# First full version of a pre-norm graph-attention layer on five hand-synchronised engines: layer norm, split-fp16 projection, factored softmax weights and neighbour sums

A Trainium2 kernel in raw Bass, reviewed for correctness before it was run.

## The reference

~~~python
import numpy as np
import jax
import jax.numpy as jnp
def _softmax(x, axis=-1):
    return jax.nn.softmax(x, axis=axis)
def _gelu(x):
    return jax.nn.gelu(x, approximate=True)
def _silu(x):
    return jax.nn.silu(x)
def _sigmoid(x):
    return jax.nn.sigmoid(x)
def _layernorm(x, axis=-1, eps=1e-05):
    m = jnp.mean(x, axis=axis, keepdims=True)
    v = jnp.var(x, axis=axis, keepdims=True)
    return (x - m) / jnp.sqrt(v + eps)
def _scatter_add(tgt, idx, src, axis=0):
    return tgt.at[idx].add(src)
def _segment_sum(src, seg, n):
    return jax.ops.segment_sum(src, seg, n)
kernel_name = 'mk_adj_preln_d1_adj_r2_539ac5'
def setup_inputs(seed: int=0):
    np.random.seed(seed)
    _w = jnp.asarray
    def _rec_inputs():
        import jax
        import jax.numpy as jnp
        _gk = jax.random.key(seed)
        x = -0.0002928 + 1 * jax.random.normal(jax.random.fold_in(_gk, 1), (4096, 256), jnp.float32)
        _a = jax.random.bernoulli(jax.random.fold_in(_gk, 2), 0.00390625, (4096, 4096))
        adj = _a.astype(jnp.int32)
        return (x, adj)
    x, adj = _rec_inputs()
    def _L0_gnn_setup():
        import jax, jax.numpy as jnp
        import numpy as np
        N = 4096
        IN_F = 256
        OUT_F = 256
        ALPHA = 0.2
        NEG_INF = -9000000000000000.0
        key = jax.random.key(seed)
        k1, k2, k3, k4, k5 = jax.random.split(key, 5)
        x = jax.random.normal(k1, (N, IN_F), dtype=jnp.float32)
        adj = jax.random.randint(k2, (N, N), 0, 2, dtype=jnp.int32)
        W = jax.random.normal(k3, (OUT_F, IN_F), dtype=jnp.float32) / np.sqrt(IN_F)
        a1 = jax.random.normal(k4, (OUT_F,), dtype=jnp.float32) / np.sqrt(2 * OUT_F)
        a2 = jax.random.normal(k5, (OUT_F,), dtype=jnp.float32) / np.sqrt(2 * OUT_F)
        return {'x': x, 'adj': adj, 'W': W, 'a1': a1, 'a2': a2}
    _L0_gnn_all = _L0_gnn_setup()
    _L0_gnn_in = {k: v for k, v in _L0_gnn_all.items() if k in ('W', 'a1', 'a2')}
    del _L0_gnn_all
    return {'x': x, 'adj': adj, 'L0_gnn_W': _L0_gnn_in['W'], 'L0_gnn_a1': _L0_gnn_in['a1'], 'L0_gnn_a2': _L0_gnn_in['a2']}
def reference(x, adj, L0_gnn_W, L0_gnn_a1, L0_gnn_a2):
    import jax
    import jax.numpy as jnp
    def _L0_gnn_ref(x, adj, W, a1, a2):
        import jax, jax.numpy as jnp
        import numpy as np
        N = 4096
        IN_F = 256
        OUT_F = 256
        ALPHA = 0.2
        NEG_INF = -9000000000000000.0
        h = x @ W.T
        src = h @ a1
        dst = h @ a2
        e = jax.nn.leaky_relu(src[:, None] + dst[None, :], negative_slope=ALPHA)
        e = jnp.where(adj == 0, jnp.float32(NEG_INF), e)
        attention = jax.nn.softmax(e, axis=1)
        h_prime = attention @ h
        return h_prime
    h = jnp.maximum(_layernorm(x, axis=-1), 0.0)
    x = x + _L0_gnn_ref(h, adj, L0_gnn_W, L0_gnn_a1, L0_gnn_a2)
    return x
_drawn_inputs = setup_inputs
def setup_inputs(seed=0):
    import zlib
    import numpy as np
    out = dict(_drawn_inputs(seed))
    spreads = {}
    factors = {'L0_gnn_a1': 4.192}
    for name, (base, spread) in spreads.items():
        noise = np.random.default_rng([zlib.crc32(name.encode()), seed]).standard_normal(out[name].shape)
        drawn = base * np.exp(spread * noise) if base else spread * noise
        out[name] = jnp.asarray(drawn.astype(out[name].dtype))
    for name, factor in factors.items():
        out[name] = (out[name] * factor).astype(out[name].dtype)
    return out
~~~

## The kernel

A first version; none has passed the check yet.

The kernel computes x + GAT(relu(layernorm(x))) with hand-written semaphores. Exponentials are factored so that each edge weight is one max against a row factor and one min against the 0/1 adjacency, with the remaining per-source factor folded into the values. Every large matmul is split into fp16 high and low parts to keep near-fp32 accuracy at fp16 speed. A narrow first group of four row blocks also builds the value splits and the broadcast row-factor table, and four groups of seven blocks then reuse them.

~~~python
import concourse.bass as bass
from concourse import mybir
from contextlib import ExitStack
def gat_layer(nc, x, adj_t, w, w_t, a1, a2, out):
    fp32, fp16, u32 = mybir.dt.float32, mybir.dt.float16, mybir.dt.uint32
    ALU, ACT, AX = mybir.AluOpType, mybir.ActivationFunctionType, mybir.AxisListType
    P = 128
    N, F = x.shape
    T = N // P
    KC = F // P
    FW = F + 2
    FD = F + 1
    EPS = 1e-5
    RB0 = 4
    RB = 7
    NG = (T - RB0) // RB
    assert RB0 + NG * RB == T
    W0, WG = RB0 * P, RB * P
    U = 8
    Q = T // U
    R = 4
    XB = 4
    CW = 512
    CB = CW // P
    HN_UP = 2.0 ** 11
    W_UP = 2.0 ** 15
    P_UP = 2.0 ** 15
    V_DOWN = 2.0 ** -15
    B_UP = 2.0 ** 14
    DEN_OVER_NUM = B_UP * V_DOWN / (HN_UP * W_UP * V_DOWN * V_DOWN)
    ctx = ExitStack()
    with ctx:
        def sb(name, shape, dt=fp32):
            return ctx.enter_context(nc.sbuf_tensor(name, shape, dt))
        def sem(name):
            return ctx.enter_context(nc.semaphore(name))
        x_sb = sb("x_sb", [P, T, F])
        h_sb = sb("h_sb", [P, T, FW])
        v_sb = sb("v_sb", [P, T, 2, F + 2], fp16)
        c_row = sb("c_row", [P, N])
        c_row0 = sb("c_row0", [P, W0])
        adj_sb = sb("adj_sb", [P, U, WG], u32)
        p_sb = sb("p_sb", [P, R, WG])
        p_hi = sb("p_hi", [P, R, WG], fp16)
        p_lo = sb("p_lo", [P, R, WG], fp16)
        out_sb = sb("out_sb", [P, RB, F])
        ident = sb("ident", [P, P])
        ones = sb("ones", [P, P])
        w_nat = sb("w_nat", [P, KC, F])
        w_f = sb("w_f", [P, KC, FW])
        w_hi = sb("w_hi", [P, KC, FW], fp16)
        w_lo = sb("w_lo", [P, KC, FW], fp16)
        a_sb = sb("a_sb", [P, KC, 2])
        squares = sb("squares", [P, KC, F])
        sumsq = sb("sumsq", [P, 2])
        norms = sb("norms", [P, 2])
        inv_norms = sb("inv_norms", [P, 2])
        w_scale = sb("w_scale", [P, 2])
        sd_scale = sb("sd_scale", [P, 1])
        den_scale = sb("den_scale", [P, 1])
        stats = sb("stats", [P, 2, nc.vector.BN_STATS_DIM])
        moments = sb("moments", [P, T, 2])
        eps_sb = sb("eps_sb", [P, 1])
        std = sb("std", [P, T])
        rstd = sb("rstd", [P, T])
        hn_sb = sb("hn_sb", [P, R, F])
        hnt_hi = sb("hnt_hi", [P, R, F], fp16)
        hnt_lo = sb("hnt_lo", [P, R, F], fp16)
        d_part = sb("d_part", [P, 1])
        d_one = sb("d_one", [1, 1])
        d_max = sb("d_max", [P, 1])
        t_col = sb("t_col", [P, T])
        dd_col = sb("dd_col", [P, T])
        c_col = sb("c_col", [P, T])
        g_col = sb("g_col", [P, T])
        b_col = sb("b_col", [P, T])
        bq_col = sb("bq_col", [P, T])
        diag = sb("diag", [P, CB, P])
        den = sb("den", [P, T])
        inv_den = sb("inv_den", [P, T])
        ps = ctx.enter_context(nc.psum_tensor("ps", [P, 8, 512], fp32))
        bank_w, bank_d, bank_c0 = 0, 1, 2
        bank_t, bank_h, bank_c = 4, 6, 4
        x_loaded = [sem(f"x_loaded{m}") for m in range(T // XB)]
        w_loaded = sem("w_loaded")
        adj_loaded = [sem(f"adj_loaded{u}") for u in range(U)]
        consts_ready = sem("consts_ready")
        dve_step = sem("dve_step")
        wa_done = sem("wa_done")
        sumsq_ready = sem("sumsq_ready")
        sumsq_summed = sem("sumsq_summed")
        norms_ready = sem("norms_ready")
        w_split = sem("w_split")
        moments_ready = sem("moments_ready")
        std_ready = sem("std_ready")
        hn_ready = sem("hn_ready")
        hn_turned = sem("hn_turned")
        hnt_hi_ready = sem("hnt_hi_ready")
        hnt_lo_ready = sem("hnt_lo_ready")
        h_done = sem("h_done")
        h_kept = sem("h_kept")
        d_part_ready = sem("d_part_ready")
        d_turned = sem("d_turned")
        d_one_ready = sem("d_one_ready")
        d_spread = sem("d_spread")
        t_ready = sem("t_ready")
        factors_ready = sem("factors_ready")
        b_ready = sem("b_ready")
        diag_ready = sem("diag_ready")
        c_spread = sem("c_spread")
        c_kept = sem("c_kept")
        v_hi_ready = sem("v_hi_ready")
        v_lo_ready = sem("v_lo_ready")
        weights_ready = sem("weights_ready")
        p_hi_ready = sem("p_hi_ready")
        p_lo_ready = sem("p_lo_ready")
        slot_free = sem("slot_free")
        rows_done = sem("rows_done")
        bank_free = sem("bank_free")
        out_ready = sem("out_ready")
        den_ready = sem("den_ready")
        inv_den_ready = sem("inv_den_ready")
        out_stored = [sem(f"out_stored{k}") for k in range(RB)]
        x_v = x.rearrange("(t p) f -> p t f", p=P)
        w_v = w.rearrange("(c p) k -> p c k", p=P)
        w_tv = w_t.rearrange("(c p) o -> p c o", p=P)
        out_v = out.rearrange("(t p) f -> p t f", p=P)
        edges = adj_t.bitcast(u32)
        block = ctx.enter_context(nc.Block())
        @block.sync
        def _(sp):
            sp.dma_start(x_sb[:, 0:XB, :], x_v[:, 0:XB, :]).then_inc(x_loaded[0], 16)
            sp.dma_start(w_nat[:], w_v).then_inc(w_loaded, 16)
            sp.dma_start(w_f[:, :, 0:F], w_tv).then_inc(w_loaded, 16)
            for n, a in enumerate((a1, a2)):
                sp.dma_start(a_sb[:, :, n], a.rearrange("(c p) -> p c", p=P),
                             allow_slow_non_contiguous=True).then_inc(w_loaded, 16)
            for m in range(1, T // XB):
                sp.dma_start(x_sb[:, m * XB:(m + 1) * XB, :], x_v[:, m * XB:(m + 1) * XB, :])\
                  .then_inc(x_loaded[m], 16)
            for u in range(U):
                sp.dma_start(adj_sb[:, u, 0:W0], edges[u * P:(u + 1) * P, 0:W0]).then_inc(adj_loaded[u], 16)
            with sp.Fori(1, Q) as q:
                for u in range(U):
                    sp.wait_ge(weights_ready, (q - 1) * U + (u + 1))
                    sp.dma_start(adj_sb[:, u, 0:W0], edges[bass.ds((q * U + u) * P, P), 0:W0])\
                      .then_inc(adj_loaded[u], 16)
            with sp.Fori(0, NG) as g:
                with sp.Fori(0, Q) as q:
                    for u in range(U):
                        sp.wait_ge(weights_ready, g * T + q * U + (T - U + u + 1))
                        sp.dma_start(adj_sb[:, u, :],
                                     edges[bass.ds((q * U + u) * P, P), bass.ds(g * WG + W0, WG)])\
                          .then_inc(adj_loaded[u], 16)
        @block.gpsimd
        def _(pool):
            nc.gpsimd.memset(ones[:], 1.0).then_inc(consts_ready, 1)
            nc.gpsimd.memset(eps_sb[:], EPS / HN_UP ** 2).then_inc(consts_ready, 1)
            pool.wait_ge(consts_ready, 2)
            nc.gpsimd.affine_select(out=ident[:], in_=ones[:], compare_op=ALU.is_equal, fill=0.0,
                                    base=0, pattern=[[-1, P]], channel_multiplier=1).then_inc(consts_ready, 1)
            for k in range(RB0):
                pool.wait_ge(out_ready, k + 1)
                pool.dma_start(out_v[:, k, :], out_sb[:, k, :]).then_inc(out_stored[k], 16)
            with pool.Fori(0, NG) as g:
                for k in range(RB):
                    pool.wait_ge(out_ready, g * RB + (RB0 + k + 1))
                    pool.dma_start(out_v[:, bass.ds(g * RB + (RB0 + k), 1), :], out_sb[:, k:k + 1, :])\
                        .then_inc(out_stored[k], 16)
            for k in range(RB):
                pool.wait_ge(out_stored[k], 16 * (NG + (k < RB0)))
        @block.scalar
        def _(act):
            act.wait_ge(sumsq_summed, 1)
            nc.scalar.activation(norms[:], ps[:, bank_w, 8:10], ACT.Sqrt).then_inc(norms_ready, 1)
            def std_of(m):
                act.wait_ge(moments_ready, (m + 1) * XB)
                nc.scalar.activation(std[:, m * XB:(m + 1) * XB], moments[:, m * XB:(m + 1) * XB, 1], ACT.Sqrt,
                                     bias=eps_sb[:, 0:1], scale=HN_UP ** -2).then_inc(std_ready, 1)
            def keep_h(t):
                act.wait_ge(h_done, t + 1)
                nc.scalar.activation(h_sb[:, t, :], ps[:, bank_h + t % 2, 0:FW], ACT.Copy).then_inc(h_kept, 1)
            act.wait_ge(consts_ready, 2)
            std_of(0)
            std_of(1)
            for t in range(T):
                act.wait_ge(hn_turned, t + 1)
                if t >= R:
                    act.wait_ge(h_done, t - R + 1)
                nc.scalar.activation(hnt_hi[:, t % R, :], ps[:, bank_t + t % 2, 0:F], ACT.Relu).then_inc(hnt_hi_ready, 1)
                if t >= 1:
                    keep_h(t - 1)
                if t % XB == XB - 1 and t // XB + 2 < T // XB:
                    std_of(t // XB + 2)
            keep_h(T - 1)
            act.wait_ge(t_ready, 1)
            nc.scalar.activation(c_col[:], t_col[:], ACT.Exp, scale=-0.8).then_inc(factors_ready, 1)
            act.wait_ge(t_ready, 2)
            nc.scalar.activation(g_col[:], dd_col[:], ACT.Exp, scale=0.8).then_inc(factors_ready, 1)
            nc.scalar.activation(b_col[:], dd_col[:], ACT.Exp, scale=0.2).then_inc(factors_ready, 1)
            act.wait_ge(c_spread, 1)
            nc.scalar.activation(c_row0[:], ps[:, bank_c0, :], ACT.Copy).then_inc(c_kept, 1)
            def split_hi(u, n, width):
                act.wait_ge(weights_ready, n + (u + 1))
                act.wait_ge(slot_free, n + (u + 1))
                nc.scalar.activation(p_hi[:, u % R, 0:width], p_sb[:, u % R, 0:width], ACT.Copy, scale=P_UP)\
                    .then_inc(p_hi_ready, 1)
            act.wait_ge(b_ready, 1)
            with act.Fori(0, Q) as q:
                for u in range(U):
                    t = q * U + u
                    nc.scalar.activation(v_sb[:, bass.ds(t, 1), 0, 0:F], h_sb[:, bass.ds(t, 1), 0:F], ACT.Copy,
                                         scale=bq_col[:, bass.ds(t, 1)]).then_inc(v_hi_ready, 1)
                    split_hi(u, q * U, W0)
                    if u % 4 == 1:
                        chunk = q * 2 + u // 4
                        act.wait_ge(c_spread, chunk + 2)
                        nc.scalar.activation(c_row[:, bass.ds(chunk * CW, CW)], ps[:, bank_c, :], ACT.Copy)\
                            .then_inc(c_kept, 1)
            with act.Fori(0, NG) as g:
                with act.Fori(0, Q) as q:
                    for u in range(U):
                        split_hi(u, g * T + q * U + T, WG)
        @block.vector
        def _(dve):
            steps = [0]
            def link(instruction):
                steps[0] += 1
                instruction.then_inc(dve_step, 1)
                dve.wait_ge(dve_step, steps[0])
            def moments_of(t):
                if t % XB == 0:
                    dve.wait_ge(x_loaded[t // XB], 16)
                link(nc.vector.bn_stats(stats[:, t % 2, :], x_sb[:, t, :]))
                nc.vector.bn_aggr(moments[:, t, :], stats[:, t % 2, :]).then_inc(moments_ready, 1)
            def rstd_of(m):
                dve.wait_ge(std_ready, m + 1)
                link(nc.vector.reciprocal(rstd[:, m * XB:(m + 1) * XB], std[:, m * XB:(m + 1) * XB]))
            def split_hn_lo(t):
                dve.wait_ge(hnt_hi_ready, t + 1)
                nc.vector.scalar_tensor_tensor(out=hnt_lo[:, t % R, :], in0=ps[:, bank_t + t % 2, 0:F], scalar=0.0,
                                               in1=hnt_hi[:, t % R, :], op0=ALU.max, op1=ALU.subtract)\
                    .then_inc(hnt_lo_ready, 1)
            for t in range(2 * XB):
                moments_of(t)
            dve.wait_ge(w_loaded, 64)
            dve.wait_ge(wa_done, 1)
            nc.vector.tensor_tensor_reduce(out=squares[:], in0=w_f[:, :, 0:F], in1=w_f[:, :, 0:F], scale=1.0, scalar=0.0,
                                           op0=ALU.mult, op1=ALU.add, accum_out=sumsq[:, 0:1])
            link(nc.vector.tensor_copy(w_f[:, :, F:FW], ps[:, bank_w, 0:2 * KC].rearrange("p (c n) -> p c n", c=KC)))
            nc.vector.tensor_tensor_reduce(out=squares[:, :, 0:2], in0=w_f[:, :, F:FW], in1=w_f[:, :, F:FW], scale=1.0,
                                           scalar=0.0, op0=ALU.mult, op1=ALU.add,
                                           accum_out=sumsq[:, 1:2]).then_inc(sumsq_ready, 1)
            dve.wait_ge(norms_ready, 1)
            link(nc.vector.tensor_scalar(norms[:], norms[:], 1e-15, None, ALU.max))
            link(nc.vector.reciprocal(inv_norms[:], norms[:]))
            link(nc.vector.tensor_scalar(w_scale[:], inv_norms[:], W_UP, None, ALU.mult))
            nc.vector.tensor_scalar(sd_scale[:], norms[:, 1:2], 1.0 / (HN_UP * W_UP), None, ALU.mult)
            link(nc.vector.tensor_scalar(den_scale[:], inv_norms[:, 0:1], 1.0 / 8.0, None, ALU.mult))
            for n, (a, b) in enumerate(((0, F), (F, FW))):
                link(nc.vector.tensor_scalar(w_hi[:, :, a:b], w_f[:, :, a:b], w_scale[:, n:n + 1], None, ALU.mult))
                last = nc.vector.scalar_tensor_tensor(out=w_lo[:, :, a:b], in0=w_f[:, :, a:b], scalar=w_scale[:, n:n + 1],
                                                      in1=w_hi[:, :, a:b], op0=ALU.mult, op1=ALU.subtract)
            last.then_inc(w_split, 1)
            rstd_of(0)
            for t in range(T):
                if t >= R:
                    dve.wait_ge(hn_turned, t - R + 1)
                nc.vector.tensor_scalar(hn_sb[:, t % R, :], x_sb[:, t, :], moments[:, t, 0:1], rstd[:, t:t + 1],
                                        ALU.subtract, ALU.mult).then_inc(hn_ready, 1)
                if t + 2 * XB < T:
                    moments_of(t + 2 * XB)
                if t >= 1:
                    split_hn_lo(t - 1)
                if t % XB == XB - 1 and t + 1 < T:
                    rstd_of(t // XB + 1)
            split_hn_lo(T - 1)
            dve.wait_ge(h_kept, T)
            link(nc.vector.tensor_reduce(d_part[:], h_sb[:, :, F + 1], AX.X, ALU.max))
            nc.vector.tensor_scalar(d_part[:], d_part[:], sd_scale[:, 0:1], None, ALU.mult).then_inc(d_part_ready, 1)
            dve.wait_ge(d_turned, 1)
            nc.vector.tensor_reduce(d_one[:], ps[0:1, bank_d, 0:P], AX.X, ALU.max).then_inc(d_one_ready, 1)
            nc.vector.tensor_scalar(t_col[:], h_sb[:, :, F], sd_scale[:, 0:1], None, ALU.mult)
            nc.vector.tensor_scalar(dd_col[:], h_sb[:, :, F + 1], sd_scale[:, 0:1], None, ALU.mult)
            dve.wait_ge(d_spread, 1)
            link(nc.vector.tensor_copy(d_max[:], ps[:, bank_d, P:P + 1]))
            nc.vector.tensor_scalar(t_col[:], t_col[:], d_max[:, 0:1], 0.0, ALU.add, ALU.max).then_inc(t_ready, 1)
            nc.vector.tensor_scalar(dd_col[:], dd_col[:], d_max[:, 0:1], None, ALU.subtract).then_inc(t_ready, 1)
            def diagonals(tiles):
                nc.vector.tensor_tensor(diag[:], ident[:, :].unsqueeze(1).to_broadcast([P, CB, P]),
                                        c_col[:, tiles].unsqueeze(2).to_broadcast([P, CB, P]), ALU.mult)\
                    .then_inc(diag_ready, 1)
            dve.wait_ge(factors_ready, 1)
            dve.wait_ge(consts_ready, 3)
            diagonals(slice(0, CB))
            dve.wait_ge(factors_ready, 3)
            nc.vector.tensor_scalar(bq_col[:], b_col[:], V_DOWN, None, ALU.mult).then_inc(b_ready, 1)
            link(nc.vector.tensor_scalar(v_sb[:, :, 0, F], b_col[:], B_UP, None, ALU.mult))
            link(nc.vector.scalar_tensor_tensor(out=v_sb[:, :, 1, F], in0=b_col[:], scalar=B_UP, in1=v_sb[:, :, 0, F],
                                                op0=ALU.mult, op1=ALU.subtract))
            def edge_weights(u, t, loads, c, width):
                dve.wait_ge(adj_loaded[u], loads)
                nc.vector.scalar_tensor_tensor(out=p_sb[:, u % R, 0:width], in0=c, scalar=g_col[:, bass.ds(t, 1)],
                                               in1=adj_sb[:, u, 0:width], op0=ALU.max, op1=ALU.min)\
                    .then_inc(weights_ready, 1)
            def split_lo(u, n, width):
                dve.wait_ge(p_hi_ready, n + (u + 1))
                nc.vector.scalar_tensor_tensor(out=p_lo[:, u % R, 0:width], in0=p_sb[:, u % R, 0:width], scalar=P_UP,
                                               in1=p_hi[:, u % R, 0:width], op0=ALU.mult, op1=ALU.subtract)\
                    .then_inc(p_lo_ready, 1)
            def values_lo(t):
                dve.wait_ge(v_hi_ready, t + 1)
                nc.vector.scalar_tensor_tensor(out=v_sb[:, bass.ds(t, 1), 1, 0:F], in0=h_sb[:, bass.ds(t, 1), 0:F],
                                               scalar=bq_col[:, bass.ds(t, 1)], in1=v_sb[:, bass.ds(t, 1), 0, 0:F],
                                               op0=ALU.mult, op1=ALU.subtract).then_inc(v_lo_ready, 1)
            def tiles_group0(q, first):
                for u in range(U):
                    edge_weights(u, q * U + u, (q + 1) * 16, c_row0[:], W0)
                    values_lo(q * U + u)
                    if u > 0 or not first:
                        split_lo(u - 1, q * U, W0)
                    if u % 4 == 0:
                        chunk = q * 2 + u // 4
                        dve.wait_ge(c_kept, chunk + 1)
                        diagonals(bass.ds(chunk * CB, CB))
            def tiles(g, q, first):
                for u in range(U):
                    edge_weights(u, q * U + u, g * (16 * Q) + (q + 1) * 16 + 16 * Q,
                                 c_row[:, bass.ds(g * WG + W0, WG)], WG)
                    if u > 0 or not first:
                        split_lo(u - 1, g * T + q * U + T, WG)
            def rows_out(k, b, done, stored, banks):
                if stored is not None:
                    dve.wait_ge(out_stored[k], stored)
                dve.wait_ge(rows_done, done)
                nc.vector.tensor_scalar(den[:, bass.ds(b, 1)], ps[:, k, F:FD], den_scale[:, 0:1], None, ALU.mult)\
                    .then_inc(den_ready, 1)
                dve.wait_ge(den_ready, done)
                nc.vector.reciprocal(inv_den[:, bass.ds(b, 1)], den[:, bass.ds(b, 1)]).then_inc(inv_den_ready, 1)
                dve.wait_ge(inv_den_ready, done)
                nc.vector.scalar_tensor_tensor(out=out_sb[:, k:k + 1, :], in0=ps[:, k:k + 1, 0:F],
                                               scalar=inv_den[:, bass.ds(b, 1)], in1=x_sb[:, bass.ds(b, 1), :],
                                               op0=ALU.mult, op1=ALU.add).then_inc(out_ready, 1)
                dve.wait_ge(out_ready, done)
                dve.sem_inc(bank_free, banks)
            dve.wait_ge(c_kept, 1)
            tiles_group0(0, True)
            with dve.Fori(1, Q) as q:
                tiles_group0(q, False)
            split_lo(U - 1, T - U, W0)
            for k in range(RB0):
                rows_out(k, k, k + 1, None, 1 if k < RB0 - 1 else RB - RB0 + 1)
            dve.wait_ge(c_kept, 2 * Q + 1)
            with dve.Fori(0, NG) as g:
                tiles(g, 0, True)
                with dve.Fori(1, Q) as q:
                    tiles(g, q, False)
                split_lo(U - 1, g * T + (2 * T - U), WG)
                for k in range(RB):
                    rows_out(k, g * RB + (RB0 + k), g * RB + (RB0 + k + 1), g * 16 + 16 * (k < RB0), 1)
        @block.tensor
        def _(pe):
            pe.sem_inc(slot_free, R)
            pe.wait_ge(w_loaded, 64)
            for c in range(KC):
                for o in range(KC):
                    last = nc.tensor.matmul(ps[:, bank_w, 2 * c:2 * c + 2], w_nat[:, o, c * P:(c + 1) * P], a_sb[:, o, :],
                                            start=(o == 0), stop=(o == KC - 1))
            last.then_inc(wa_done, 1)
            pe.wait_ge(consts_ready, 1)
            pe.wait_ge(sumsq_ready, 1)
            nc.tensor.matmul(ps[:, bank_w, 8:10], ones[:], sumsq[:], start=True, stop=True).then_inc(sumsq_summed, 1)
            def turn(t):
                pe.wait_ge(hn_ready, t + 1)
                if t >= 2:
                    pe.wait_ge(hnt_lo_ready, t - 1)
                for c in range(KC):
                    last = nc.tensor.transpose(ps[:, bank_t + t % 2, c * P:(c + 1) * P],
                                               hn_sb[:, t % R, c * P:(c + 1) * P], ident[:])
                last.then_inc(hn_turned, 1)
            def project(t):
                pe.wait_ge(hnt_hi_ready, t + 1)
                if t >= 2:
                    pe.wait_ge(h_kept, t - 1)
                o = ps[:, bank_h + t % 2, 0:FW]
                for c in range(KC):
                    a = hnt_hi[:, t % R, c * P:(c + 1) * P]
                    nc.tensor.matmul(o, a, w_hi[:, c, :], start=(c == 0), stop=False)
                    nc.tensor.matmul(o, a, w_lo[:, c, :], start=False, stop=False)
                pe.wait_ge(hnt_lo_ready, t + 1)
                for c in range(KC):
                    last = nc.tensor.matmul(o, hnt_lo[:, t % R, c * P:(c + 1) * P], w_hi[:, c, :],
                                            start=False, stop=(c == KC - 1))
                last.then_inc(h_done, 1)
            pe.wait_ge(consts_ready, 3)
            pe.wait_ge(w_split, 1)
            turn(0)
            for t in range(T):
                if t + 1 < T:
                    turn(t + 1)
                project(t)
            pe.wait_ge(d_part_ready, 1)
            nc.tensor.transpose(ps[0:1, bank_d, 0:P], d_part[:], ident[:]).then_inc(d_turned, 1)
            pe.wait_ge(d_one_ready, 1)
            nc.tensor.matmul(ps[:, bank_d, P:P + 1], ones[0:1, :], d_one[:], start=True, stop=True).then_inc(d_spread, 1)
            def spread_c(bank, chunks):
                pe.wait_ge(diag_ready, chunks)
                nc.tensor.matmul(ps[:, bank, :], ones[:], diag[:], start=True, stop=True).then_inc(c_spread, 1)
            spread_c(bank_c0, 1)
            def sums(u, t, n, blocks, first, last, freed, done):
                pe.wait_ge(p_hi_ready, n + (u + 1))
                for k in range(blocks):
                    a = p_hi[:, u % R, k * P:(k + 1) * P]
                    if first and freed is not None:
                        pe.wait_ge(bank_free, freed + (k + 1))
                    for part in range(2):
                        nc.tensor.matmul(ps[:, k, 0:FD], a, v_sb[:, bass.ds(t, 1), part, 0:FD],
                                         start=first and part == 0, stop=False, skip_group_check=True)
                pe.wait_ge(p_lo_ready, n + (u + 1))
                for k in range(blocks):
                    m = nc.tensor.matmul(ps[:, k, 0:FD], p_lo[:, u % R, k * P:(k + 1) * P],
                                         v_sb[:, bass.ds(t, 1), 0, 0:FD], start=False, stop=last, skip_group_check=True)
                    if last:
                        m.then_inc(rows_done, 1)
                    elif k == blocks - 1:
                        m.then_inc(slot_free, 1)
                if last:
                    pe.wait_ge(rows_done, done)
                    pe.sem_inc(slot_free, 1)
            def tiles_group0(q, first, last):
                for u in range(U):
                    pe.wait_ge(v_lo_ready, q * U + (u + 1))
                    sums(u, q * U + u, q * U, RB0, first and u == 0, last and u == U - 1, None, RB0)
                    if u % 4 == 1:
                        spread_c(bank_c, q * 2 + (u // 4 + 2))
            def tiles(g, q, first, last):
                for u in range(U):
                    sums(u, q * U + u, g * T + q * U + T, RB, first and u == 0, last and u == U - 1,
                         g * RB, g * RB + (RB0 + RB))
            tiles_group0(0, True, False)
            with pe.Fori(1, Q - 1) as q:
                tiles_group0(q, False, False)
            tiles_group0(Q - 1, False, True)
            pe.wait_ge(c_kept, 2 * Q + 1)
            with pe.Fori(0, NG) as g:
                tiles(g, 0, True, False)
                with pe.Fori(1, Q - 1) as q:
                    tiles(g, q, False, False)
                tiles(g, Q - 1, False, True)
def kernel(x, adj, L0_gnn_W, L0_gnn_a1, L0_gnn_a2):
    import numpy as np
    import concourse.bacc as bacc
    from concourse.bass_utils import run_bass_kernel_spmd as run
    w = np.asarray(L0_gnn_W)
    arrays = {
        "x": np.ascontiguousarray(x),
        "adj_t": np.ascontiguousarray(np.asarray(adj).T),
        "w": np.ascontiguousarray(w),
        "w_t": np.ascontiguousarray(w.T),
        "a1": np.ascontiguousarray(L0_gnn_a1),
        "a2": np.ascontiguousarray(L0_gnn_a2),
    }
    nc = bacc.Bacc("TRN2", target_bir_lowering=False, num_devices=1)
    args = [nc.dram_tensor(name, a.shape, mybir.dt.from_np(a.dtype), kind="ExternalInput").ap()
            for name, a in arrays.items()]
    out = nc.dram_tensor("out", arrays["x"].shape, mybir.dt.float32, kind="ExternalOutput").ap()
    gat_layer(nc, *args, out)
    return run(nc, [arrays], core_ids=[0]).results[0]["out"]
~~~

## The check

The check is the build for the chip, then a run in the instruction-level simulator with its race detector on. The run must end, and the outputs must be finite and agree with the reference within bounds. The ways it can end:

A. it passes
B. a data race: two accesses to the same memory (SBUF, PSUM or DRAM) that nothing orders, a PSUM bank conflict among them
C. a semaphore race: a wait that different increments can meet, or an increment or clear that is not ordered with a wait and can change what the wait sees
D. deadlock or hang: instructions wait on each other for ever, whether the build finds the cycle, the simulator stops, or the run times out
E. NaN or inf turns up in an output or on the way
F. wrong values: finite, but they differ from the reference by more than the check allows
G. a read of memory that was never written or still holds another tile's data, or an access out of bounds
H. the build refuses the kernel: no space, an operand or instruction that the hardware rules do not allow, or a check of the builder such as low-precision accumulation
I. the chip stops the program with an error

## The review, before the run

**Order across the first group's loop (highest risk).** Three engines form a ring in `tiles_group0`, so each engine's program order matters. Take q = 0.

- ACT, per `u`: write the high value (`v_hi_ready`), run `split_hi(u)`, and at `u % 4 == 1` run `act.wait_ge(c_spread, chunk + 2)`. At u = 1 that wait needs `c_spread` = 2. The high value of tile 2, which makes `v_hi_ready` = 3, comes after it.
- PE, per `u`: run `sums(u, ...)`, then at `u % 4 == 1` run `spread_c(bank_c, ...)`. The second increment of `c_spread` therefore follows all of `sums(1)`, which contains `pe.wait_ge(p_lo_ready, n + (u + 1))`, needing 2.
- DVE, per `u`: run `edge_weights(u)`, `values_lo(u)`, then `split_lo(u - 1)`. The second increment of `p_lo_ready` is `split_lo(1)`, issued at u = 2 after `values_lo(2)`. That call begins with `dve.wait_ge(v_hi_ready, t + 1)`, needing 3.

The counts when everything stops are `c_spread` = 1 (only the `bank_c0` spread), `p_lo_ready` = 1 and `v_hi_ready` = 2. ACT waits for PE, PE for DVE, and DVE for ACT. No other instruction increments any of the three, and each queue is in order, so no timing avoids the cycle. Moving `spread_c` ahead of the low half of `sums`, moving ACT's copy one tile later, or putting `split_lo(u - 1)` ahead of `values_lo` would break it.

**Projection pipeline.** `turn(t + 1)` runs before `project(t)`. `hn_sb`, `hnt_hi` and `hnt_lo` have R = 4 slots, guarded by `hn_turned` and `h_done` at t-R+1. Transpose banks 4/5 are guarded by `hnt_lo_ready` ≥ t-1, and projection banks 6/7 by `h_kept` ≥ t-1. The `std_of` lookahead is two batches. No cycle here.

**Adjacency slots.** The reload of slot u waits for `weights_ready` at exactly the previous use: `g * T + q * U + (T - U + u + 1)`. Each `adj_loaded[u]` has one DMA in flight, and its total of 64 + 256 matches the waits.

**p slots.** `slot_free` starts at 4, so tile n needs tiles up to n-4 finished. `p_sb` reuse is ordered through `p_hi_ready`, which `split_lo(n-2)` waits for.

**PSUM banks.** Bank 0 is read out before the norm matmul, behind `sumsq_ready`. Banks 1 and 2 are drained before the sums, through DVE's `c_kept` wait. Bank 4 is protected by `pe.wait_ge(c_kept, 2 * Q + 1)`, and 1 + 8 increments match 9. `bank_free` gets 3 + 4 = 7, then 7 per group. Each accumulation bank holds one open group, so `start` clears no neighbour, under the zero-region rule of the Trainium skill's "PSUM — Partial Sum Buffer".

**Same-engine dependencies.** Short read-after-write chains on DVE go through `link` or their own semaphores. The concurrent ACT and DVE writes to `v_sb` touch disjoint columns (0:F against F).

**Output.** `out_stored[k]` waits of `g * 16 + 16 * (k < RB0)` and the final pool waits match the stores.

**Numerics.** Normalised x times 2^11 stays below about 32,700, the scaled weights below 32,768, and p times 2^15 is at most 32,768, so all fit fp16. The factorisation max(c, g)·b is right for either sign of s + dmax. The scale of num/den works out to 8·‖W‖, which `den_scale` supplies. With about 16 neighbours per row, an empty row is very unlikely.

**Space and shapes.** SBUF use is about 203 KB of 208 KiB per partition. About sixty semaphores are declared. The matmuls pair 3-D moving operands (`diag[:]`, `v_sb[:, bass.ds(t, 1), ...]`) with 2-D outputs of equal element count. These and the register-offset scalars leave a small build risk.

**Least trusted place:** the position of the `c_spread` wait and of `spread_c` relative to the low-half split in the first group.

Chances: A 2%, B 3%, C 2%, D 86%, E 1%, F 1%, G 1%, H 4%, I 0%.

Forecast: D.

## The result

The version deadlocked.

~~~text
DeadlockException: Deadlock detected!
simulate(): machine quiescent with 29 timeline(s) still parked — deadlock:
  core 0 I-1169: parked on SemWait { wait: SyncWait { sync_type: semaphore, id: 142, ant_name: Some("v_hi_ready"), wait_mode: sem_ge_imm, wait_value: Some(3), wait_reg: None }, receive_overhead_ns: 7 }
  core 0 I-1171: parked on DeviceAcquire { device: Engine { engine: DVE, component: WAIT_STAGE }, role: OTHER, parts: DeviceParts { mask: 65535, mode: 0 } }
  core 0 I-1173: parked on DeviceAcquire { device: Engine { engine: DVE, component: WAIT_STAGE }, role: OTHER, parts: DeviceParts { mask: 65535, mode: 0 } }
  core 0 I-1175: parked on DeviceAcquire { device: Engine { engine: DVE, component: WAIT_STAGE }, role: OTHER, parts: DeviceParts { mask: 65535, mode: 0 } }
  core 0 I-1177: parked on DeviceAcquire { device: Engine { engine: DVE, component: WAIT_STAGE }, role: OTHER, parts: DeviceParts { mask: 65535, mode: 0 } }
  core 0 I-1179: parked on DeviceAcquire { device: Engine { engine: DVE, component: WAIT_STAGE }, role: OTHER, parts: DeviceParts { mask: 65535, mode: 0 } }
  core 0 I-1181: parked on DeviceAcquire { device: Engine { engine: DVE, component: WAIT_STAGE }, role: OTHER, parts: DeviceParts { mask: 65535, mode: 0 } }
  core 0 I-1183: parked on DeviceAcquire { device: Engine { engine: DVE, component: WAIT_STAGE }, role: OTHER, parts: DeviceParts { mask: 65535, mode: 0 } }
  core 0 I-1185: parked on DeviceAcquire { device: Engine { engine: DVE, component: WAIT_STAGE }, role: OTHER, parts: DeviceParts { mask: 65535, mode: 0 } }
  core 0 I-1193: parked on DeviceAcquire { device: Engine { engine: DVE, component: ISSUE_QUEUE }, role: OTHER, parts: DeviceParts { mask: 65535, mode: 0 } }
  core 0 I-2338: parked on DeviceAcquire { device: Engine { engine: PE, component: WAIT_STAGE }, role: OTHER, parts: DeviceParts { mask: 65535, mode: 0 } }
  core 0 I-2338: parked on SemWait { wait: SyncWait { sync_type: semaphore, id: 146, ant_name: Some("p_lo_ready"), wait_mode: sem_ge_imm, wait_value: Some(2), wait_reg: None }, receive_overhead_ns: 29 }
  core 0 I-2339: parked on DeviceAcquire { device: Engine { engine: PE, component: WAIT_STAGE }, role: OTHER, parts: DeviceParts { mask: 65535, mode: 0 } }
  core 0 I-2340: parked on DeviceAcquire { device: Engine { engine: PE, component: WAIT_STAGE }, role: OTHER, parts: DeviceParts { mask: 65535, mode: 0 } }
  core 0 I-2341: parked on DeviceAcquire { device: Engine { engine: PE, component: WAIT_STAGE }, role: OTHER, parts: DeviceParts 
~~~

## The repair

A later version passed the same check. Against the failing version:

~~~diff
--- before.py
+++ after.py
@@ -212,7 +212,7 @@
                     nc.scalar.activation(v_sb[:, bass.ds(t, 1), 0, 0:F], h_sb[:, bass.ds(t, 1), 0:F], ACT.Copy,
                                          scale=bq_col[:, bass.ds(t, 1)]).then_inc(v_hi_ready, 1)
                     split_hi(u, q * U, W0)
-                    if u % 4 == 1:
+                    if u % 4 == 2:
                         chunk = q * 2 + u // 4
                         act.wait_ge(c_spread, chunk + 2)
                         nc.scalar.activation(c_row[:, bass.ds(chunk * CW, CW)], ps[:, bank_c, :], ACT.Copy)\
@@ -429,10 +429,10 @@
                     pe.sem_inc(slot_free, 1)
             def tiles_group0(q, first, last):
                 for u in range(U):
+                    if u % 4 == 1:
+                        spread_c(bank_c, q * 2 + (u // 4 + 2))
                     pe.wait_ge(v_lo_ready, q * U + (u + 1))
                     sums(u, q * U + u, q * U, RB0, first and u == 0, last and u == U - 1, None, RB0)
-                    if u % 4 == 1:
-                        spread_c(bank_c, q * 2 + (u // 4 + 2))
             def tiles(g, q, first, last):
                 for u in range(U):
                     sums(u, q * U + u, g * T + q * U + T, RB, first and u == 0, last and u == U - 1,
~~~

## Which parts matter

Each of these was run through the same check:

- only the part of the repair at lines 215 to 215 (from `if u % 4 == 1:`) of the failing version: passed the check
- only the part of the repair at lines 432 to 435 (from `pe.wait_ge(v_lo_ready, q * U + (u + 1))`) of the failing version: passed the check

## Why

The fault is a three-engine cycle in the first group's loop, in the pass with q = 0 and at u = 1 and u = 2. Three in-order queues are involved.

**ACT.** In code order it writes the high value of tile 0, runs `split_hi(0)`, writes the high value of tile 1 and runs `split_hi(1)`. `v_hi_ready` is then 2. At u = 1 the test `if u % 4 == 1:` is true, chunk is 0, and `act.wait_ge(c_spread, chunk + 2)` asks for 2. The high value of tile 2, which would bring `v_hi_ready` to 3, comes after that wait.

**PE.** Before the loop, `spread_c(bank_c0, 1)` brings `c_spread` to 1. In the loop come `sums` for tile 0, `sums` for tile 1, and only then `spread_c(bank_c, q * 2 + (u // 4 + 2))`, which would bring `c_spread` to 2. Inside `sums` for tile 1 stands `pe.wait_ge(p_lo_ready, n + (u + 1))`, which asks for 2.

**DVE.** The first `split_lo` is skipped at u = 0. At u = 1, `split_lo(0)` brings `p_lo_ready` to 1. At u = 2 the order is `edge_weights`, `values_lo(2)`, `split_lo(1)`. `values_lo(2)` begins with `dve.wait_ge(v_hi_ready, t + 1)`, which asks for 3. The increment of `p_lo_ready` to 2 belongs to `split_lo(1)`, behind that wait.

So ACT waits for PE's second spread, PE waits for DVE's low half of tile 1, and DVE waits for ACT's high value of tile 2. Each holder sits behind its own engine's wait.

The message fits this. DVE is parked on `v_hi_ready` with `wait_value: Some(3)`, and PE on `p_lo_ready` with `wait_value: Some(2)`. The other DVE entries are queued behind on `WAIT_STAGE` and `ISSUE_QUEUE`. The printed text ends before any ACT wait appears, so the third leg is read from the code.

The repair has two parts, and each passed alone.

- **ACT, `if u % 4 == 2:`.** The high value of tile 2 and `split_hi(2)` now come before the `c_spread` wait. `values_lo(2)` can run, then `split_lo(1)`, then PE finishes tile 1 and reaches its unmoved `spread_c`. `chunk` uses `u // 4`, which is the same for u = 1 and u = 2, so the counts and table positions are unchanged.
- **PE, `spread_c` moved to the top of the trip.** At u = 1, within the loop, it now follows only the `v_lo_ready` wait and `sums` for tile 0. That needs `p_lo_ready` at 1, and DVE supplies it from high values ACT writes before its wait. The spread also needs `diag_ready` at 2, which DVE supplies at the end of its u = 0 step.

Either part removes one edge of the cycle, at u = 5 as well as at u = 1, so neither is needed once the other is in. Both cure the fault: no wait was dropped or lowered, and the copy still follows its spread. Having both adds slack between the spread and its copy. No line of the repair is unrelated.

The evidence does not settle which part runs faster, or whether having both helps. Putting `split_lo(u - 1)` ahead of `values_lo` should also break the cycle, since it needs only `p_hi_ready` at 2, but that was not run.

## On a chip

The chip would hang as well: the three waits follow from program order and no timing satisfies them. The Trainium skill's "TensorE: Matmul & The Clock Gate" states that the ScalarE and VectorE queues are strict FIFO and that matmuls stay in program order, and its "Debugging Trainium Hangs" lists unsatisfiable semaphore waits as a cause of hangs. No chip run is shown.

## The review in hindsight

The review named the cause and chose the right letter. The deciding step was to write out each engine's program order for one trip and find where the missing increment sits: "The counts when everything stops are `c_spread` = 1 (only the `bank_c0` spread), `p_lo_ready` = 1 and `v_hi_ready` = 2." The tool's two printed waits, for `v_hi_ready` at 3 and `p_lo_ready` at 2, are exactly one above the review's counts.

It also accounted for the one-tile lag of `split_lo(u - 1)`. Without that lag the low half of tile 1 would not sit behind the wait for tile 2's high value, and the ring would not close.

Of its three proposed cures, moving ACT's copy one tile later is the ACT part of the repair, and it passed alone. Moving `spread_c` ahead of the low half is close to the PE part, which went further and put it ahead of the whole `sums` call. The reordering on DVE was not run. The places it found safe are consistent with the repaired version passing, since the repair moves the spread into bank 4 and the copy out of it but changes none of the guards named there.

## What to carry to other kernels

Where one engine's work on a tile is delayed by a step, as `split_lo(u - 1)` is here, write the engines' program orders side by side and locate each awaited increment. An increment placed after a wait in its own queue cannot help to meet that wait. For a side task threaded through a pipelined loop, check whether its producer can come earlier in the trip or its consumer later: here moving either by about one tile was enough. Matching totals of increments and waits do not show this, because the totals were the same before and after the repair.
